# Instruction-order change around units 4 and 5: hi/lo splitting, bank evacuation and conditioning-weight add

A Trainium2 kernel in Tile, reviewed for correctness before it was run.

## The reference

~~~python
import numpy as np
import jax
import jax.numpy as jnp
def _softmax(x, axis=-1):
    return jax.nn.softmax(x, axis=axis)
def _gelu(x):
    return jax.nn.gelu(x, approximate=True)
def _silu(x):
    return jax.nn.silu(x)
def _sigmoid(x):
    return jax.nn.sigmoid(x)
def _layernorm(x, axis=-1, eps=1e-05):
    m = jnp.mean(x, axis=axis, keepdims=True)
    v = jnp.var(x, axis=axis, keepdims=True)
    return (x - m) / jnp.sqrt(v + eps)
def _scatter_add(tgt, idx, src, axis=0):
    return tgt.at[idx].add(src)
def _segment_sum(src, seg, n):
    return jax.ops.segment_sum(src, seg, n)
kernel_name = 'mk_cond_resid_d1_seqx_r2_4806c4'
def setup_inputs(seed: int=0):
    np.random.seed(seed)
    _w = jnp.asarray
    def _rec_inputs():
        import jax
        import jax.numpy as jnp
        _rk = jax.random.key(seed)
        x = 0.000341 + 1 * jax.random.normal(jax.random.fold_in(_rk, 1), (4, 1024, 512), jnp.float32)
        _lenS = 1024 - jax.random.randint(jax.random.fold_in(_rk, 7), (4,), 0, max(1, 1024 // 4) + 1, jnp.int32)
        _lenS2 = 1024 - jax.random.randint(jax.random.fold_in(_rk, 8), (4,), 0, max(1, 1024 // 4) + 1, jnp.int32)
        cond_512 = -0.003599 + 1.01223 * jax.random.normal(jax.random.fold_in(_rk, 11), (4, 256), jnp.float32)
        return (x, cond_512)
    x, cond_512 = _rec_inputs()
    def _L0_cond_setup():
        import jax, jax.numpy as jnp
        import numpy as np
        B, L, D = (8, 1024, 512)
        key = jax.random.key(seed)
        k0, k1, k2, k3 = jax.random.split(key, 4)
        hidden0 = jax.random.normal(k0, (B, D // 2), dtype=jnp.float32)
        hidden1 = jax.random.normal(k1, (B, D // 2), dtype=jnp.float32)
        x = jax.random.normal(k2, (B, L, D), dtype=jnp.float32)
        W = jax.random.normal(k3, (3 * D, D), dtype=jnp.float32) * (1.0 / np.sqrt(3 * D))
        b = jnp.zeros((D,), dtype=jnp.float32)
        return {'hidden0': hidden0, 'hidden1': hidden1, 'x': x, 'W': W, 'b': b}
    _L0_cond_all = _L0_cond_setup()
    _L0_cond_in = {k: v for k, v in _L0_cond_all.items() if k in ('W', 'b')}
    del _L0_cond_all
    return {'x': x, 'cond_512': cond_512, 'L0_cond_W': _L0_cond_in['W'], 'L0_cond_b': _L0_cond_in['b']}
def reference(x, cond_512, L0_cond_W, L0_cond_b):
    import jax
    import jax.numpy as jnp
    def _L0_cond_ref(hidden0, hidden1, x, W, b):
        import jax, jax.numpy as jnp
        import numpy as np
        B, L, D = (8, 1024, 512)
        hidden = jnp.concatenate([hidden0, hidden1], axis=-1)
        x_mean = jnp.mean(x, axis=1, keepdims=True)
        ones_L = jnp.ones((1, L, 1), dtype=x.dtype)
        fused = jnp.concatenate([x, x_mean * ones_L, hidden[:, None, :] * ones_L], axis=-1)
        relation = jax.nn.relu(jnp.einsum('bld,do->blo', fused, W) + b)
        return relation
    x = x + _L0_cond_ref(cond_512, cond_512, x, L0_cond_W, L0_cond_b)
    return x
_drawn_inputs = setup_inputs
def setup_inputs(seed=0):
    import zlib
    import numpy as np
    out = dict(_drawn_inputs(seed))
    spreads = {'L0_cond_b': (0.0, 0.1)}
    factors = {}
    for name, (base, spread) in spreads.items():
        noise = np.random.default_rng([zlib.crc32(name.encode()), seed]).standard_normal(out[name].shape)
        drawn = base * np.exp(spread * noise) if base else spread * noise
        out[name] = jnp.asarray(drawn.astype(out[name].dtype))
    for name, factor in factors.items():
        out[name] = (out[name] * factor).astype(out[name].dtype)
    return out
~~~

## The kernel before

This version passed the check below.

~~~python
from contextlib import ExitStack
import concourse.bass as bass
import concourse.tile as tile
from concourse import mybir
from concourse._compat import with_exitstack
from concourse.masks import make_identity
F32 = mybir.dt.float32
F32R = mybir.dt.float32r
BF16 = mybir.dt.bfloat16
AF = mybir.ActivationFunctionType
ALU = mybir.AluOpType
AX = mybir.AxisListType
PSUM = bass.MemoryType.PSUM
WAYS = "KKKKKKKKKKKKBBBBBBBBBBBBBBBBIIII"
ORDER = """
W0@a fill X0.0 X0.1 W1 fill relu fill W2 fill X0.2 fill W3 fill X0.3 Z4.0 y0.0@d y0.1@a y0.2@p half T0.0 T0.1 h0.0
T0.2 T0.3 half quart wh0r@d p0.0.0r h0.1 wh0l@d p0.0.0l wl0r@p l0.0@d h0.2 wl0l@p y1.0@d y1.1@a p0.0.1 h0.3 l0.1@d
T1.0 T1.1 T1.2 T1.3 wh1@d h1.0 p0.0.2 l1.0@d h1.1 p0.1.0 p1.0.0 Z4.2 h1.2 p0.1.1 l0.2@d l0.3@d wl1@p p1.0.2 l1.1@d
h1.3 p1.0.1 Z4.1 p1.1.0 wh2@a l1.2@d p1.1.1 y2.0@d p0.2.0 wl2@p l1.3@d T2.0 T2.1 T2.2 T2.3 p1.2.0 Z4.3 Z5.0 Z5.2 Z5.1
Z5.3 p0.2.1 h2.0 h2.1 h2.2 h2.3 l2.0@d l2.1@d wh3@a C p1.2.1 p0.1.2 p1.1.2 l2.2@d p2.2 l2.3@d wl3@d p2.0.0 p2.0.1
p0.2.2 V p0.3.0 B p1.3.0 y3.0@d p0.3.1 p1.3.1 T3.0 T3.1 T4.1 T3.2 T3.3 p1.2.2 p0.3.2 h3.0 p2.1 h3.1 K0@a T4.3 p1.3.2
l3.0@d p3.0 h3.2 l3.1@d p3.1 l3.2@d h4.1 l4.1@p p5.1 T5.1 h5.1 l5.1@d T4.0 h4.3 Z6.3 l4.3@p p4.1 t3 t2 p3.2 p2.0.2
h3.3 l3.3@d t1 t0 T4.2 p5.3 p3.3 ac0@p Z6.1 K1@a h4.0 Z6.0 p2.3 h4.2 T5.3 l4.2@d T5.2 p4.2 ac1@d p4.3 g0.0 l4.0@d p4.0
T5.0 g0.1 h5.2 K2@d p5.2 h5.0 l5.2@d p6.2 d0.0 d0.1 h5.3 l5.3@p to0 p5.0 Z6.2 as0 M0 l5.0@d T6.1 g1.0 d1.0 p6.1 K4@a
T6.3 g1.1 M1 T6.2 h6.1 K5@a p6.0 l6.1@p p6.3 K6@a p7.2 g2.0 M3 h6.3 p7.1 m0.0 T6.0 h6.0 K3@d p7.3 p7.0 l6.3@p p9.1
m0.1 M2 m0.2 m0.3 Z7.2 K7@a Z7.3 Z7.0 Z7.1 f0 l6.0@d fa0 h6.2 vh0 p8.1 p10.3 Z8.0 Z8.3 Z8.2 vl0 Z8.1 Z9.0 Z9.2 d2.0
l6.2@d Z9.1 T7.3 d1.1 Z9.3 T7.1 T7.0 X1.0 p10.1 g2.1 d2.1 p9.3 T7.2 Z10.0 X2.0 Z10.2 p10.0 pb0 bc0@a b1@p h7.3 h7.1
h7.0 p11.3 p10.2 l7.0@d h7.2 b2@d p9.0 l7.3@p as1 to1 p9.2 r1@a l7.1@p l7.2@d p8.0 p11.2 p12.3 p8.2 r2@a m1.0 K9@a
p8.3 F1@p S1 Z10.1 X3.0 Z10.3 T8.3 p11.0 T8.1 h8.3 p12.2 b0@p m1.1 h8.1 p12.0 T8.2 K8@a p12.1 b3@p g3.0 T8.0 p11.1
K10@a m1.2 X1.1 h8.2 d3.0 p13.1 m1.3 h8.0 p14.0 l8.0@d f1 b4@p p13.3 r0@a l8.2@d p14.1 r3@a T9.2 l8.3@p p15.0 fa1
p13.0 T9.0 vh1 F2@p S2 Z11.0 X2.1 Z11.2 p15.1 K11@a vl1 p13.2 F0@d S0 Z11.1 b6@p p15.2 T9.3 pb1 l8.1@p p14.3 bc1@a as2
p14.2 K13 F3@p r6@a p16.0 K12 h9.3 p15.3 K14 h9.2 l9.3@p T9.1 p17.0 b5@d h9.1 p19.3 b9@p h9.0 p17.3 r4@a l9.0@d p19.2
to2 g3.1 l9.2@d F4@p S4 Z11.3 X3.1 S3 p16.2 r5@a m2.0 p18.3 K15 b8@p p18.2 m2.1 p16.3 d3.1 m2.2 p19.0 m2.3 p18.1 F5@p
S5 X5.0 T10.0 p16.1 f2 fa2 p20.3 b11@p T10.3 p17.2 vh2 h10.0 vl2 p17.1 F6@p S6 X4.0 X4.1 h10.3 T10.2 p19.1 l9.1@d b7@p
p20.0 pb2 p18.0 bc2@a l10.3@p h10.2 p20.2 K17 r7@a p20.1 K16 as3 F7@p S7 X7.0 X6.1 X5.1 p22.2 T10.1 l10.0@d p21.3
h10.1 T11.0 r8@a p21.1 l10.1@p K19 r11@a p22.1 r9@a l10.2@d b10@p p22.0 r14@a K18 p21.2 r13@a T11.1 h11.0 p24.2 F13@p
S13 T11.2 h11.1 p24.1 T11.3 h11.2 F8@p F9@d S9 S8 X6.0 p21.0 r15@a p24.0 r10@a F11@p S11 X7.1 K20 h11.3 p22.3 K21
r17@a p23.1 to3 r21@a p23.0 F10@p S10 m3.0 r18@a p23.3 r20@a m3.1 p26.1 l11.3@p m3.2 p25.0 K22 F21@p S21 p23.2 m3.3
r22@a p26.2 F15@p S15 f3 p24.3 r12@a fa3 p27.3 F17@p S17 K23 vh3 p25.1 r16@a vl3 p25.2 r19@a F16@p S16 r23@a p26.0
l11.0@d p25.3 F19@p S19 pb3 p26.3 bc3@a F12@p S12 P28 p27.1 K25 p27.2 l11.2@d P30 F18@p p28.2 F14@d S14 S18 r25@a
p30.2 l11.1@p K26 p28.0 F25@d S25 P31l p27.0 F23@p S23 r26@a p30.0 K24 p31.2l F26@p K27 p31.0l r24@a P29 p31.3l F20@p
p30.3 p31.1l P31r F31l S31l S26 F22@d S22 S20 p29.1 p28.1 r27@d p29.0 F24@d S24 F27@p p28.3 p29.3 F28 S28 S27 p30.1
p29.2 F30 S30 p31.1r F29 S29 p31.0r p31.3r p31.2r F31r S31r
""".split()
@with_exitstack
def kernel_body(
    ctx: ExitStack,
    tc: tile.TileContext,
    x: bass.AP,
    cond: bass.AP,
    W: bass.AP,
    b: bass.AP,
    out: bass.AP,
):
    nc = tc.nc
    B, L, D = x.shape
    H = cond.shape[1]
    P, Q, NQ = 128, 32, 4
    J = D // P
    KH = H // P
    NK = L // P
    NT = B * NK
    LAST = NT - 1
    HALF = D // 2
    S_BUFS, O_BANKS, Z_BUFS, X_SLOTS, PARKS = 14, 5, 3, 6, 12
    E = 4
    UNITS = [(0, 1), (1, 1), (2, 1), (3, 1), (4, 2), (6, 2)] + [(t, 4) for t in range(8, NT, 4)]
    BY_PE = (0, 1, 2, 3)
    Y_PARTS = {0: [(0, 1), (1, 1), (2, 2)], 1: [(0, 2), (2, 2)]}
    X_SLOT = [2, 3, 4, 5, 0, 1, 2, 3]
    X_PARTS = {0: [(0, 1), (1, 1), (2, 1), (3, 1)]}
    W_SLOT, COND_SLOT = 0, 1
    big = ctx.enter_context(tc.tile_pool(name="big", bufs=1))
    banks = ctx.enter_context(tc.tile_pool(name="banks", bufs=1, space=PSUM))
    ctx.enter_context(tc.manual_schedule())
    def sb(name, shape, dtype=F32):
        return big.tile(shape, dtype, name=name)
    xs = [sb(f"x{i}", [P, 4, D]) for i in range(X_SLOTS)]
    zs = [sb(f"z{i}", [P, 4 * NQ, P]) for i in range(Z_BUFS)]
    w_hi = sb("w_hi", [P, J, D], F32R)
    w_lo = sb("w_lo", [P, J, D], F32R)
    w_mean = sb("w_mean", [P, J, D])
    his = [sb(f"hi{i}", [P, D], F32R) for i in range(S_BUFS)]
    los = [sb(f"lo{i}", [P, D], F32R) for i in range(S_BUFS)]
    parks = [sb(f"o{i}", [P, D]) for i in range(PARKS)]
    biases = [sb(f"bias{r}", [P, D]) for r in range(B)]
    wc = sb("wc", [P, KH, D])
    turned = [sb(f"xT{i}", [P, D]) for i in range(2)]
    terms = [sb(f"term{i}", [P, D]) for i in range(2)]
    conds = [sb(f"cond{i}", [P, D]) for i in range(2)]
    fold = sb("fold", [P // 2, D])
    v_acc = sb("v_acc", [P, D], F32R)
    b_sb = sb("b_sb", [P, D])
    c_sb = biases[B - 1][:Q, :H]
    ones = sb("ones", [P, P], F32R)
    cT = sb("cT", [P, KH, Q])
    sums = sb("sums", [P, B, J, 6])
    tot = sb("tot", [P, B, J])
    pre = sb("pre", [P, J, 3])
    one = sb("one", [P, 1])
    ident = terms[1][:, :P]
    ps_o = [banks.tile([P, D], F32, name=f"po{i}") for i in range(O_BANKS)]
    ps_x = [banks.tile([P, D], F32, name=f"px{i}") for i in range(2)]
    acc = banks.tile([P, D], F32, name="acc")
    nc_of = {"d": nc.vector, "a": nc.scalar, "p": nc.gpsimd}
    xv = x.rearrange("r (k p) d -> r p k d", p=P)
    ov = out.rearrange("r (k p) d -> r p k d", p=P)
    zv = x.rearrange("r (n t) (i d) -> r i t n d", t=Q, i=NQ)
    Wv = W.rearrange("(s q j e) o -> s j q e o", s=3, j=J, e=E)
    nc.vector.memset(one, 1.0)
    nc.vector.memset(c_sb, 0.0)
    nc.vector.memset(sums, 0.0)
    make_identity(nc, ident)
    nc.gpsimd.memset(b_sb, 0.0)
    nc.gpsimd.memset(ones.bitcast(F32), 1.0)
    ones16 = nc.const_aps.tensor(1.0, [P, D], BF16)
    def fill(n=D):
        nc.tensor.matmul(ps_o[2][:, :n], lhsT=ones16[:, :P], rhs=ones16[:, :n], start=True, stop=True)
    tasks = {}
    def task(name):
        def put(f):
            assert name not in tasks, name
            tasks[name] = f
        return put
    def dma(e, **kw):
        (nc.scalar if e == "a" else nc.sync).dma_start(**kw)
    def x_tile(t):
        return xs[X_SLOT[t // 4]][:, t % 4, :]
    unit_of = [u for u, (_, n) in enumerate(UNITS) for _ in range(n)]
    row_units = [[u for u, (t, _) in enumerate(UNITS) if t // NK == r] for r in range(B)]
    place, used = {}, 0
    for u, (t0, n) in enumerate(UNITS):
        for j in range(J):
            place[u, j] = (used + j * n // 4) % S_BUFS, j * n % 4 * P
        used += n
    def z_of(u):
        t0, n = UNITS[u]
        return zs[(t0 // 4 - 1) % Z_BUFS][:, t0 % 4 * NQ : (t0 % 4 + n) * NQ]
    @task("relu")
    def _(e):
        nc.scalar.activation(one, one, AF.Relu)
    for u, (t0, n) in enumerate(UNITS):
        r, k0 = divmod(t0, NK)
        if u in BY_PE:
            continue
        z = z_of(u)
        for i in range(NQ):
            @task(f"Z{u}.{i}")
            def _(e, z=z, r=r, i=i, k0=k0, n=n):
                dma(e, out=z[i * Q : (i + 1) * Q], in_=zv[r, i, :, k0 * NQ : (k0 + n) * NQ, :])
    for j in range(J):
        @task(f"W{j}")
        def _(e, j=j):
            dma(e, out=xs[W_SLOT][:, j], in_=Wv[0, j])
        @task(f"M{j}")
        def _(e, j=j):
            dma(e, out=w_mean[:, j], in_=Wv[1, j])
    @task("V")
    def _(e):
        dma(
            e, out=xs[COND_SLOT].rearrange("p (s k) o -> p s k o", s=2),
            in_=W[2 * D : 3 * D].rearrange("(s p k) o -> p s k o", p=P, k=KH),
        )
    @task("C")
    def _(e):
        dma(e, out=c_sb[:B], in_=cond)
    @task("B")
    def _(e):
        dma(e, out=b_sb[0:1, :], in_=b.rearrange("(o d) -> o d", o=1))
    for g in range(NT // 4):
        for h, (i, n) in enumerate(X_PARTS.get(g, [(0, 2), (2, 2)])):
            @task(f"X{g}.{h}")
            def _(e, g=g, i=i, n=n):
                r, k = divmod(4 * g + i, NK)
                dma(e, out=xs[X_SLOT[g]][:, i : i + n], in_=xv[r, :, k : k + n, :])
    for j in range(J):
        for h, d in (("", slice(0, D)), ("l", slice(0, HALF)), ("r", slice(HALF, D))):
            @task(f"wh{j}{h}")
            def _(e, j=j, d=d):
                src, dst = xs[W_SLOT][:, j, d], w_hi[:, j, d]
                if e == "a":
                    nc.scalar.activation(dst, src, AF.Copy)
                else:
                    nc_of[e].tensor_copy(dst, src)
            @task(f"wl{j}{h}")
            def _(e, j=j, d=d):
                nc_of[e].tensor_tensor(w_lo[:, j, d], xs[W_SLOT][:, j, d], w_hi[:, j, d].bitcast(F32), ALU.subtract)
    def gathered(t):
        return parks[PARKS - 1 - t]
    for t in range(sum(UNITS[u][1] for u in BY_PE)):
        for h, (j0, n) in enumerate(Y_PARTS.get(t, [(0, J)])):
            @task(f"y{t}.{h}")
            def _(e, t=t, j0=j0, n=n):
                dst = gathered(t).rearrange("p (j a e) -> p j a e", j=J, e=E)[:, j0 : j0 + n]
                src = x_tile(t).rearrange("p (a j e) -> p j a e", j=J, e=E)[:, j0 : j0 + n]
                if e == "a":
                    nc.scalar.activation(dst, src, AF.Copy)
                else:
                    nc_of[e].tensor_copy(dst, src)
    for u, (t0, n) in enumerate(UNITS):
        r = t0 // NK
        s = row_units[r].index(u)
        for j in range(J):
            buf, col = place[u, j]
            m = n * P
            if u == 0:
                xT = ((ps_x[0], ps_x[1], ps_o[4], ps_o[4])[j])[:, j % 2 * m : (j % 2 + 1) * m]
            elif u in BY_PE:
                xT = (ps_o[4] if u == 3 and j == 1 else (acc, ps_o[3], ps_x[0], ps_x[1])[j])[:, :m]
            else:
                xT = (turned if j % 2 else ps_x)[j // 2][:, :m]
            @task(f"T{u}.{j}")
            def _(e, u=u, j=j, t0=t0, n=n, xT=xT):
                if u in BY_PE:
                    for i in range(n):
                        v = gathered(t0 + i)[:, j * P : (j + 1) * P]
                        nc.tensor.transpose(xT[:, i * P : (i + 1) * P], v, ident)
                    return
                nc.vector.transpose(
                    xT.rearrange("p (n q e) -> p n q e", q=Q // E, e=E),
                    z_of(u).rearrange("p n (q j e) -> p n j q e", j=J, e=E)[:, :, j],
                )
            @task(f"h{u}.{j}")
            def _(e, r=r, j=j, s=s, xT=xT, buf=buf, col=col, m=m):
                nc.scalar.activation(
                    his[buf][:, col : col + m], xT, AF.Copy, accum_out=sums[:, r, j, s : s + 1]
                )
            @task(f"l{u}.{j}")
            def _(e, xT=xT, buf=buf, col=col, m=m):
                nc_of[e].tensor_tensor(
                    los[buf][:, col : col + m], xT, his[buf][:, col : col + m].bitcast(F32), ALU.subtract
                )
    for q in range(NQ):
        @task(f"t{q}")
        def _(e, q=q):
            nc.vector.transpose(
                cT[q * Q : (q + 1) * Q],
                c_sb.rearrange("r (q a k) -> r q k a", q=NQ, k=KH)[:, q],
            )
    for k in range(KH):
        @task(f"ac{k}")
        def _(e, k=k):
            nc_of[e].tensor_tensor(wc[:, k], xs[COND_SLOT][:, k], xs[COND_SLOT][:, KH + k], ALU.add)
    for r in range(B):
        for k in range(KH):
            @task(f"g{r}.{k}")
            def _(e, r=r, k=k):
                nc.scalar.activation(terms[k], wc[:, k], AF.Copy, scale=cT[:, k, r : r + 1])
            @task(f"d{r}.{k}")
            def _(e, r=r, k=k):
                nc.gpsimd.tensor_tensor(conds[r % 2], conds[r % 2] if k else b_sb, terms[k], ALU.add)
        @task(f"to{r}")
        def _(e, r=r, n=len(row_units[r])):
            on = nc_of[e or "p"]
            add, v = on.tensor_tensor, sums[:, r]
            if n == 6:
                add(pre, v[:, :, :3], v[:, :, 3:6], ALU.add)
                add(pre[:, :, 0], pre[:, :, 0], pre[:, :, 2], ALU.add)
                v = pre
            add(tot[:, r], v[:, :, 0], v[:, :, 1], ALU.add)
            on.tensor_scalar(tot[:, r], tot[:, r], 1.0 / L, None, ALU.mult)
        @task(f"as{r}")
        def _(e, r=r):
            nc.scalar.activation(acc, conds[r % 2], AF.Copy)
        for j in range(J):
            @task(f"m{r}.{j}")
            def _(e, r=r, j=j):
                nc.vector.scalar_tensor_tensor(
                    acc, w_mean[:, j, :], tot[:, r, j : j + 1], acc, ALU.mult, ALU.add
                )
        low, high = slice(0, P // 2), slice(P // 2, P)
        @task(f"f{r}")
        def _(e, low=low, high=high):
            nc.scalar.activation(fold, acc[high], AF.Copy)
        @task(f"fa{r}")
        def _(e, low=low):
            nc.vector.tensor_tensor(acc[low], acc[low], fold, ALU.add)
        @task(f"vh{r}")
        def _(e, low=low):
            nc.scalar.activation(v_acc[low], acc[low], AF.Copy)
        @task(f"vl{r}")
        def _(e, low=low, high=high):
            nc.vector.tensor_tensor(v_acc[high], acc[low], v_acc[low].bitcast(F32), ALU.subtract)
        @task(f"pb{r}")
        def _(e):
            nc.tensor.matmul(acc, lhsT=ones, rhs=v_acc, start=True, stop=True)
        @task(f"bc{r}")
        def _(e, r=r):
            nc.scalar.activation(biases[r], acc, AF.Copy)
    FILLS = {"fill": D, "half": HALF, "quart": P}
    done = []
    def bank(t, h=0):
        return ps_o[(t + h) % O_BANKS]
    def product(t, j, n, h=None, part=None):
        u = unit_of[t]
        buf, col = place[u, j]
        a = (his, los, his)[n][buf]
        col += (t - UNITS[u][0]) * P
        m = (w_hi, w_hi, w_lo)[n][:, j]
        v = bank(t, h or 0)
        if h is not None:
            m, v = m[:, h * HALF : (h + 1) * HALF], v[:, :HALF]
        key = (t, h)
        if part is not None:
            v, m = v[:, part], m[:, part]
        nc.tensor.matmul(
            v, lhsT=a[:, col : col + P], rhs=m, start=WAYS[t] != "I" and key not in done,
            stop=done.count(key) == 3 * J - 1, skip_group_check=True,
        )
        if part is None or key not in done:
            done.append(key)
    for t in range(NT):
        for j in range(J):
            for n in range(3):
                @task(f"p{t}.{j}.{n}")
                def _(e, t=t, j=j, n=n):
                    product(t, j, n)
                for h in range(2):
                    @task(f"p{t}.{j}.{n}{'lr'[h]}")
                    def _(e, t=t, j=j, n=n, h=h):
                        product(t, j, n, part=slice(h * HALF, (h + 1) * HALF))
            @task(f"p{t}.{j}")
            def _(e, t=t, j=j):
                for n in range(3):
                    product(t, j, n)
            for h in range(2):
                @task(f"p{t}.{j}{'lr'[h]}")
                def _(e, t=t, j=j, h=h):
                    for n in range(3):
                        product(t, j, n, h)
    park_of = {t: i % PARKS for i, t in enumerate(t for t in range(NT) if WAYS[t] != "I")}
    for t in range(NT):
        r, k = divmod(t, NK)
        if t == LAST:
            for h in range(2):
                d = slice(h * HALF, (h + 1) * HALF)
                @task(f"P{t}{'lr'[h]}")
                def _(e, t=t, r=r, h=h, d=d):
                    nc.scalar.activation(bank(t, h)[:, :HALF], biases[r][:, d], AF.Copy)
                @task(f"F{t}{'lr'[h]}")
                def _(e, t=t, h=h, d=d):
                    nc.vector.scalar_tensor_tensor(
                        x_tile(t)[:, d], bank(t, h)[:, :HALF], 0.0, x_tile(t)[:, d], ALU.max, ALU.add
                    )
                @task(f"S{t}{'lr'[h]}")
                def _(e, t=t, r=r, k=k, d=d):
                    dma(e, out=ov[r, :, k, d], in_=x_tile(t)[:, d])
            continue
        @task(f"S{t}")
        def _(e, t=t, r=r, k=k):
            dma(e, out=ov[r, :, k, :], in_=x_tile(t))
        if WAYS[t] == "I":
            @task(f"P{t}")
            def _(e, t=t, r=r):
                nc.scalar.activation(bank(t), biases[r], AF.Copy)
            @task(f"F{t}")
            def _(e, t=t):
                nc.vector.scalar_tensor_tensor(x_tile(t), bank(t), 0.0, x_tile(t), ALU.max, ALU.add)
            continue
        o = parks[park_of[t]]
        if WAYS[t] == "K":
            @task(f"K{t}")
            def _(e, t=t, o=o):
                if e == "d":
                    nc.vector.tensor_copy(o, bank(t))
                else:
                    nc.scalar.activation(o, bank(t), AF.Copy)
            @task(f"b{t}")
            def _(e, o=o, r=r):
                nc_of[e].tensor_tensor(o, o, biases[r], ALU.add)
        else:
            @task(f"K{t}")
            def _(e, t=t, o=o, r=r):
                nc.vector.tensor_tensor(o, bank(t), biases[r], ALU.add)
        @task(f"r{t}")
        def _(e, o=o):
            if e == "d":
                nc.vector.tensor_scalar(o, o, 0.0, None, ALU.max)
            else:
                nc.scalar.activation(o, o, AF.Relu)
        @task(f"F{t}")
        def _(e, t=t, o=o):
            if e == "g":
                nc.vector.scalar_tensor_tensor(x_tile(t), o, 0.0, x_tile(t), ALU.max, ALU.add)
            else:
                nc_of[e].tensor_tensor(x_tile(t), o, x_tile(t), ALU.add)
    for name in ORDER:
        if name in FILLS:
            fill(FILLS[name])
            continue
        name, _, engine = name.partition("@")
        tasks.pop(name)(engine)
_INS = ["x", "cond_512", "L0_cond_W", "L0_cond_b"]
_OUTS = [((4, 1024, 512), "float32")]
def kernel(**inputs):
    import numpy as _np
    import concourse.bacc as _bacc
    import concourse.tile as _tile
    from concourse import mybir as _mybir
    from concourse.bass_utils import run_bass_kernel_spmd as _run
    nc = _bacc.Bacc("TRN2", target_bir_lowering=False, num_devices=1)
    arrays, args = {}, []
    for name in _INS:
        a = _np.ascontiguousarray(inputs[name])
        arrays[f"in_{name}_dram"] = a
        args.append(nc.dram_tensor(f"in_{name}_dram", a.shape, _mybir.dt.from_np(a.dtype), kind="ExternalInput").ap())
    for i, (shape, dtype) in enumerate(_OUTS):
        dt = _mybir.dt.from_np(_np.dtype(dtype))
        args.append(nc.dram_tensor(f"out_{i}_dram", shape, dt, kind="ExternalOutput").ap())
    with _tile.TileContext(nc) as tc:
        kernel_body(tc, *args)
    r = _run(nc, [arrays], core_ids=[0])
    return r.results[0]["out_0_dram"]
~~~

## The change

The kernel computes x plus a ReLU of a fused linear layer, splitting float32 operands into float32r high and low parts so that three matmul products recover precision. A hand-written `ORDER` list fixes the instruction sequence under `tc.manual_schedule()`. This edit retimes one stretch of the list. The low-part subtraction for unit 4, block 0 goes earlier on VectorE, its high-part activation goes ahead of the `K1` evacuation on ScalarE, and the second conditioning-weight add goes to GpSimd, so that products 4.0 and 5.0 have their operands sooner.

~~~diff
--- before.py
+++ after.py
@@ -19,9 +19,9 @@
 h1.3 p1.0.1 Z4.1 p1.1.0 wh2@a l1.2@d p1.1.1 y2.0@d p0.2.0 wl2@p l1.3@d T2.0 T2.1 T2.2 T2.3 p1.2.0 Z4.3 Z5.0 Z5.2 Z5.1
 Z5.3 p0.2.1 h2.0 h2.1 h2.2 h2.3 l2.0@d l2.1@d wh3@a C p1.2.1 p0.1.2 p1.1.2 l2.2@d p2.2 l2.3@d wl3@d p2.0.0 p2.0.1
 p0.2.2 V p0.3.0 B p1.3.0 y3.0@d p0.3.1 p1.3.1 T3.0 T3.1 T4.1 T3.2 T3.3 p1.2.2 p0.3.2 h3.0 p2.1 h3.1 K0@a T4.3 p1.3.2
 l3.0@d p3.0 h3.2 l3.1@d p3.1 l3.2@d h4.1 l4.1@p p5.1 T5.1 h5.1 l5.1@d T4.0 h4.3 Z6.3 l4.3@p p4.1 t3 t2 p3.2 p2.0.2
-h3.3 l3.3@d t1 t0 T4.2 p5.3 p3.3 ac0@p Z6.1 K1@a h4.0 Z6.0 p2.3 h4.2 T5.3 l4.2@d T5.2 p4.2 ac1@d p4.3 g0.0 l4.0@d p4.0
+h3.3 l3.3@d t1 t0 T4.2 l4.0@d p5.3 p3.3 ac0@p Z6.1 h4.0 K1@a Z6.0 p2.3 h4.2 T5.3 l4.2@d T5.2 p4.2 ac1@p p4.3 g0.0 p4.0
 T5.0 g0.1 h5.2 K2@d p5.2 h5.0 l5.2@d p6.2 d0.0 d0.1 h5.3 l5.3@p to0 p5.0 Z6.2 as0 M0 l5.0@d T6.1 g1.0 d1.0 p6.1 K4@a
 T6.3 g1.1 M1 T6.2 h6.1 K5@a p6.0 l6.1@p p6.3 K6@a p7.2 g2.0 M3 h6.3 p7.1 m0.0 T6.0 h6.0 K3@d p7.3 p7.0 l6.3@p p9.1
 m0.1 M2 m0.2 m0.3 Z7.2 K7@a Z7.3 Z7.0 Z7.1 f0 l6.0@d fa0 h6.2 vh0 p8.1 p10.3 Z8.0 Z8.3 Z8.2 vl0 Z8.1 Z9.0 Z9.2 d2.0
 l6.2@d Z9.1 T7.3 d1.1 Z9.3 T7.1 T7.0 X1.0 p10.1 g2.1 d2.1 p9.3 T7.2 Z10.0 X2.0 Z10.2 p10.0 pb0 bc0@a b1@p h7.3 h7.1
~~~

## The check

The check is the build for the chip, then a run in the instruction-level simulator with its race detector on. The run must end, and the outputs must be finite and agree with the reference within bounds. The ways it can end:

A. it passes
B. a data race: two accesses to the same memory (SBUF, PSUM or DRAM) that nothing orders, a PSUM bank conflict among them
C. a semaphore race: a wait that different increments can meet, or an increment or clear that is not ordered with a wait and can change what the wait sees
D. deadlock or hang: instructions wait on each other for ever, whether the build finds the cycle, the simulator stops, or the run times out
E. NaN or inf turns up in an output or on the way
F. wrong values: finite, but they differ from the reference by more than the check allows
G. a read of memory that was never written or still holds another tile's data, or an access out of bounds
H. the build refuses the kernel: no space, an operand or instruction that the hardware rules do not allow, or a check of the builder such as low-precision accumulation
I. the chip stops the program with an error

## The review, before the run

Only one line of `ORDER` changes. Task bodies, tiles and shapes stay the same, so the question is whether every reader still follows its writer in program order. Tile derives its dependencies from that order.

**`l4.0` against `h4.0` (least trust).** The new line reads `T4.2 l4.0@d p5.3 p3.3 ac0@p Z6.1 h4.0 K1@a`. The old one had `h4.0` first and `l4.0@d` well after it.

`l{u}.{j}` computes `los = xT - his`, with `his[buf][:, col : col + m].bitcast(F32)` as its second input. `h{u}.{j}` is the task that writes that region of `his`. The subtraction is now emitted before its producer.

Tile cannot repair this. It sees a read followed by a write, so it makes `h4.0` wait for `l4.0` (write after read). It never makes `l4.0` wait for `h4.0`.

**What those bytes hold.** `place[u, j] = (used + j * n // 4) % S_BUFS, j * n % 4 * P`. Units 0 to 3 each have n=1, so `used` is 4 at unit 4, which has n=2.
- j=0 gives buffer 4, columns 0:256.
- j=1 gives buffer 4, columns 256:512.
- j=2 and j=3 give buffer 5.

Units 0 to 3 use buffers 0 to 3. Buffer 4 does not come round again until the index wraps past 14. Before `l4.0`, only `h4.1` has written `his[4]`, in columns 256:512. The tile therefore has its slot, but columns 0:256 were never written. No memset covers `his`, and the pool has `bufs=1` with a separate name per tile, so no older data lies there.

The simulator fills such bytes with NaN. `l4.0` therefore writes `xT - NaN = NaN` into `los[4][:, 0:256]`. `h4.0` later writes a correct high part, but nothing recomputes the low part because `tasks.pop(name)` runs each task once.

`p4.0` then uses columns 0:128 as `lhsT` in its n=1 product, and `p5.0` uses columns 128:256. NaN enters the accumulators of tiles 4 and 5 and goes on through `K4` and `K5`. On real memory with finite leftovers, the low part would simply be wrong.

**`xT` of unit 4, j=0.** It is `ps_x[0][:, :256]`, written by `T4.0` before both readers. `T5.0`, which overwrites it, still comes after `h4.0` and `l4.0`. Safe.

**PSUM bank sharing.** `l4.0` (VectorE) and `h4.0` (ScalarE) both read `ps_x[0]`. The write-after-read edge on `his[4]` orders them, so there is no collision.

**`h4.0` before `K1@a`.** `K1` reads `bank(1)`, which is `ps_o[1]`, and tile 1's last product `p1.3.2` is earlier. The next user of that bank is tile 6, whose first product `p6.2` comes later in the list. Safe.

**`ac1@p`.** It adds two SBUF slices of `xs[COND_SLOT]` into `wc[:, 1]`. GpSimd touches no PSUM here. `V` is earlier, and the reader `g0.1` is later and cross-engine, so Tile orders it. `X1.0` overwrites the slot much later. Safe.

**Deadlock.** `l4.0` needs only `T4.0`, which is earlier on VectorE. `h4.0` needs `l4.0`. No edge runs backwards, so there is no cycle.

**Semaphores and races.** Tile generates all semaphores, and the misordered pair is still synchronised, in the wrong direction. The race detector has nothing to report.

**Build.** Shapes and dtypes are unchanged, and each task name in `ORDER` still appears once. A partial-region read of a tile that already has a slot should build.

The failure is a read of unwritten `his[4]`. The open question is whether the tool reports it as the unwritten read or as the NaN that `l4.0` produces. With NaN filling, the NaN report is slightly more likely.

Chances: A 2%, B 1%, C 1%, D 1%, E 52%, F 3%, G 39%, H 1%, I 0%.

Forecast: E.

## The result

The version read memory that it had not written, or went out of bounds.

~~~text
RuntimeError: Attempt to read data for sbuf tensor hi4_79 (id: 22) accessed memory that's uninitialized
~~~

## Why

**The fault.** The changed line of `ORDER` now reads `T4.2 l4.0@d p5.3 p3.3 ac0@p Z6.1 h4.0 K1@a`. In the version that passed, `h4.0` came before `l4.0@d`. The loop at the end of `kernel_body` emits tasks in list order with `tasks.pop(name)(engine)`, so the consumer is now emitted before its producer.

Task `l4.0` subtracts `his[buf][:, col : col + m].bitcast(F32)` from `xT`. Task `h4.0` is the one that writes `his[buf][:, col : col + m]`. Dependencies follow emission order, so `h4.0` can be held until `l4.0` has read, but nothing makes `l4.0` wait for `h4.0`.

**Which bytes.** Units 0 to 3 each hold one tile, so `used` is 4 at unit 4, and that unit has n=2. The line `place[u, j] = (used + j * n // 4) % S_BUFS, j * n % 4 * P` gives:
- block 0: buffer 4, column 0;
- block 1: buffer 4, column 256;
- blocks 2 and 3: buffer 5.

With `m = n * P` = 256, `l4.0` reads columns 0:256 of `his[4]`. Before it in the list, only `h4.1` has written that tile, in columns 256:512. Units 0 to 3 use buffers 0 to 3, and the index returns to buffer 4 only at unit 8. No memset touches `his`.

**The message.** The tiles are named `f"hi{i}"`, so `hi4_79` is `his[4]`. The tool says that tile was read while uninitialized. It names neither the instruction nor the columns, but elimination leaves one reader:
- `l4.1`, `p5.1` and `p4.1` read columns at or above 256, after `h4.1`;
- `p4.0` and `p5.0` read columns below 256, after `h4.0`;
- the readers of unit 8, block 2, come after `h8.2`, which writes the whole tile;
- only `l4.0` reads columns 0:256 before `h4.0`.

**The repair.** No repair is shown. The smallest one is to put `l4.0@d` anywhere after `h4.0` and before `p4.0`, for example `h4.0 l4.0@d K1@a` (not run). It restores the producer-before-consumer order, so it would cure the cause. A memset of `his[4]` would only silence this message and leave wrong values: the low part would be computed from the memset value, while the product would still use the later, correct high part.

**Unrelated lines.** Moving `h4.0` ahead of `K1@a` does not cause the fault. `K1` still precedes `p6.2`, the next product in `ps_o[1]`. Changing `ac1@d` to `ac1@p` does not cause it either: both engines can add SBUF slices, and `V` precedes it while `g0.1` follows.

**Not settled.** The run stopped at this read, so nothing after it was exercised. Whether the other two edits pass the whole check, and whether they gain time, is not shown.

## On a chip

By the code, yes: `l4.0` would subtract whatever bytes lie in `his[4]`, and `h4.0` would write the correct high part afterwards, so `los[4]` would not match it. Zero leftovers, for example, would give a low part equal to the whole of x, and the products of tiles 4 and 5 would count that block about twice. No chip run is shown.

## The review in hindsight

The review found the cause and worked it out correctly: "The subtraction is now emitted before its producer", with columns 0:256 of `his[4]` never written. It then chose E over G.

The step that went wrong is the last one: "With NaN filling, the NaN report is slightly more likely." The review had put the right question, unwritten read or NaN, but answered it by following the value downstream to `los[4]` instead of by which event comes first. The read of unwritten columns happens before any NaN result exists, so a checker that tracks initialization objects at the operand. The run showed just that: "accessed memory that's uninitialized". The review's own section "What those bytes hold" already described a read of unwritten memory, which is the earlier event.

There is one harmless slip. The review says `X1.0` overwrites the conditioning slot. `X_SLOT` sends group 1 to slot 3; slot 1 (`COND_SLOT`) is reused by group 5, through `X5.0` and `X5.1`. Both come far later than `ac1@p`, so the verdict of safe stands.

## What to carry to other kernels

When an edit only reorders a hand-written instruction list, check for each moved entry that every operand's writer still comes earlier in the list, down to the column range. Dependency tracking follows emission order, so a consumer placed ahead of its producer becomes a write-after-read edge, with no deadlock to warn of it. A tile partly written by a neighbouring task is not enough: here one half of the tile was written and the other half was read. When predicting how such a fault shows, take the earliest event, the unwritten read, before the NaN it would produce.
